# Upper-triangle entries of per-batch Gram matrices of 64 feature vectors

A Trainium2 kernel in raw Bass, and a series of changes to it. Each change is traced through the code, then its result is given.

The kernel takes 2048 batches in 128 units of 16: the sync engine loads a unit into one of eight `x_sb` slots, the tensor engine transposes it into `xt_ps`, the scalar engine copies it to `xt_sb`, and 16 matmuls write eight pairs of 64×64 Gram matrices into `gram_ps`. After every four units the vector engine transposes 32×32 blocks of `gram_ps` into `square`, and for every two such groups 33 copies pack the upper-triangle rows into a slot of `upper` and `lower`. The scalar engine's queue then stores that slot with four DMAs, each adding 16 to `stored[s]`. The sync, tensor, scalar and vector engines run `body(0)` with a Python integer, then `Fori(1, TURNS)` with a register for turns 1 to 7, and the tensor, scalar and vector engines finish with tail calls that pass the integer `TURNS - 1`. Counting semaphores order every hand-over and every reuse of a slot, and waits that would concern unused slots are left out by Python tests when the program is built.

## The reference

~~~python
import numpy as np
import jax
import jax.numpy as jnp
def _softmax(x, axis=-1):
    return jax.nn.softmax(x, axis=axis)
def _gelu(x):
    return jax.nn.gelu(x, approximate=True)
def _silu(x):
    return jax.nn.silu(x)
def _sigmoid(x):
    return jax.nn.sigmoid(x)
def _layernorm(x, axis=-1, eps=1e-05):
    m = jnp.mean(x, axis=axis, keepdims=True)
    v = jnp.var(x, axis=axis, keepdims=True)
    return (x - m) / jnp.sqrt(v + eps)
def _scatter_add(tgt, idx, src, axis=0):
    return tgt.at[idx].add(src)
def _segment_sum(src, seg, n):
    return jax.ops.segment_sum(src, seg, n)
kernel_name = 'mk_rec_standalone_d1_rec_r8_6679c5'
def setup_inputs(seed: int=0):
    np.random.seed(seed)
    _w = jnp.asarray
    def _rec_inputs():
        import jax
        import jax.numpy as jnp
        _rk = jax.random.key(seed)
        r_x = 0.00021031 + 1.00007 * jax.random.normal(jax.random.fold_in(_rk, 1), (2048, 64, 128), jnp.float32)
        return r_x
    r_x = _rec_inputs()
    def _L0_rec_setup():
        import jax, jax.numpy as jnp
        import numpy as np
        NUM_FEATURES = 64
        _IU, _JU = np.triu_indices(NUM_FEATURES, k=1)
        key = jax.random.key(seed)
        x = jax.random.normal(key, (512, NUM_FEATURES, 128), dtype=jnp.float32)
        return {'x': x}
    _L0_rec_all = _L0_rec_setup()
    _L0_rec_in = {k: v for k, v in _L0_rec_all.items() if k in ()}
    del _L0_rec_all
    return {'r_x': r_x}
def reference(r_x):
    import jax
    import jax.numpy as jnp
    def _L0_rec_ref(x):
        import jax, jax.numpy as jnp
        import numpy as np
        NUM_FEATURES = 64
        _IU, _JU = np.triu_indices(NUM_FEATURES, k=1)
        gram = jnp.einsum('bfd,bgd->bfg', x, x)
        return gram[:, _IU, _JU]
    y = _L0_rec_ref(r_x)
    return y
_drawn_inputs = setup_inputs
def setup_inputs(seed=0):
    import zlib
    import numpy as np
    out = dict(_drawn_inputs(seed))
    spreads = {}
    factors = {}
    for name, (base, spread) in spreads.items():
        noise = np.random.default_rng([zlib.crc32(name.encode()), seed]).standard_normal(out[name].shape)
        drawn = base * np.exp(spread * noise) if base else spread * noise
        out[name] = jnp.asarray(drawn.astype(out[name].dtype))
    for name, factor in factors.items():
        out[name] = (out[name] * factor).astype(out[name].dtype)
    return out
~~~

## The kernel

This version passes the check below.

~~~python
def build(nc, x, out):
    import concourse.mybir as mybir
    from contextlib import ExitStack
    fp32 = mybir.dt.float32
    ALU = mybir.AluOpType
    P = 128
    BLK = 32
    B, F, D = x.shape
    NOUT = out.shape[1]
    FPP = 8
    UB = P * FPP // F
    PAIRS = UB // 2
    UNITS = B // UB
    GU = BLK // PAIRS
    GROUPS = UNITS // GU
    SG = 2
    STORES = GROUPS // SG
    SU = SG * GU
    HF = F // 2
    XS, TS, XTS, QS = 8, 2, 4, 2
    BODY = 2 * SU
    TURNS = UNITS // BODY
    GB = BODY // GU
    SB = BODY // SU
    N0 = sum(F - 1 - i for i in range(HF))
    N1 = NOUT - N0
    PIECES = [(half, i, 2) for i in range(0, HF - 2, 2) for half in (0, 1)]
    PIECES += [(0, HF - 2, 1), (1, HF - 2, 1), (0, HF - 1, 1)]
    x_units = x.rearrange("(u b) (g t) d -> u (b g) (t d)", b=UB, t=FPP)
    out_turns = out.rearrange("(a g b h) n -> a h b g n", g=GB, b=BLK, h=2)
    with ExitStack() as ctx:
        def sb(name, shape):
            return ctx.enter_context(nc.sbuf_tensor(name, shape, fp32))
        def sem(name):
            return ctx.enter_context(nc.semaphore(name))
        x_sb = sb("x_sb", [P, XS, FPP * D])
        xt_sb = sb("xt_sb", [P, XTS, UB * F])
        square = sb("square", [P, QS, SG, HF * F])
        upper = sb("upper", [P, QS, SG, N0])
        lower = sb("lower", [P, QS, SG, N1])
        ident = sb("ident", [P, P])
        xt_ps = ctx.enter_context(nc.psum_tensor("xt_ps", [P, TS, FPP, P], fp32))
        gram_ps = ctx.enter_context(nc.psum_tensor("gram_ps", [P, BLK, F], fp32))
        ident_zeroed = sem("ident_zeroed")
        ident_ready = sem("ident_ready")
        loaded = [sem(f"loaded{s}") for s in range(XS)]
        transposed = sem("transposed")
        moved = sem("moved")
        grams = sem("grams")
        swapped = sem("swapped")
        packed = sem("packed")
        stored = [sem(f"stored{s}") for s in range(QS)]
        block = ctx.enter_context(nc.Block())
        def first(turn):
            return isinstance(turn, int) and turn == 0
        def turns(eng, body):
            body(0)
            with eng.Fori(1, TURNS) as turn:
                body(turn)
        @block.gpsimd
        def _(pool):
            nc.gpsimd.memset(ident[:, :], 0.0).then_inc(ident_zeroed, 1)
            pool.wait_ge(ident_zeroed, 1)
            nc.gpsimd.affine_select(out=ident[:, :], in_=ident[:, :], compare_op=ALU.not_equal, fill=1.0,
                                    base=0, pattern=[[-1, P]], channel_multiplier=1).then_inc(ident_ready, 1)
        @block.sync
        def _(sp):
            def body(turn):
                for k in range(BODY):
                    if not (first(turn) and k < XS):
                        sp.wait_ge(transposed, turn * BODY + k - XS + 1)
                    sp.dma_start(x_sb[:, k % XS, :], x_units[turn * BODY + k]).then_inc(loaded[k % XS], 16)
            turns(sp, body)
        @block.tensor
        def _(pe):
            def transpose_unit(turn, k):
                pe.wait_ge(loaded[k % XS], 16 * (turn * (BODY // XS) + k // XS + 1))
                if not (first(turn) and k < TS):
                    pe.wait_ge(moved, turn * BODY + k - TS + 1)
                for t in range(FPP):
                    last = nc.tensor.transpose(xt_ps[:, k % TS, t, :], x_sb[:, k % XS, t * D:(t + 1) * D],
                                               ident[:, :])
                last.then_inc(transposed, 1)
            def gram_unit(turn, k):
                pe.wait_ge(moved, turn * BODY + k + 1)
                if k % GU == 0 and not (first(turn) and turn * BODY + k < GU):
                    pe.wait_ge(swapped, turn * GB + k // GU)
                for m in range(PAIRS):
                    pair = k % GU * PAIRS + m
                    for h in range(2):
                        xb = xt_sb[:, k % XTS, (2 * m + h) * F:(2 * m + h + 1) * F]
                        last = nc.tensor.matmul(gram_ps[h * F:(h + 1) * F, pair, :], xb, xb, start=True, stop=True)
                last.then_inc(grams, 1)
            def body(turn):
                for k in range(BODY):
                    transpose_unit(turn, k)
                    if k > 0:
                        gram_unit(turn, k - 1)
                    elif not first(turn):
                        gram_unit(turn - 1, BODY - 1)
            pe.wait_ge(ident_ready, 1)
            turns(pe, body)
            gram_unit(TURNS - 1, BODY - 1)
        @block.scalar
        def _(act):
            def move_unit(turn, k):
                act.wait_ge(transposed, turn * BODY + k + 1)
                if not (first(turn) and turn * BODY + k < XTS):
                    act.wait_ge(grams, turn * BODY + k - XTS + 1)
                nc.scalar.copy(xt_sb[:, k % XTS, :].rearrange("d (c t) -> d t c", t=FPP),
                               xt_ps[:, k % TS, :, :]).then_inc(moved, 1)
            def store(turn, s):
                act.wait_ge(packed, (turn * SB + s + 1) * len(PIECES))
                for h in range(2):
                    for half, rows, cols in ((0, upper, slice(0, N0)), (1, lower, slice(N0, NOUT))):
                        p0 = h * F + half * HF
                        n = cols.stop - cols.start
                        dst = out_turns[turn, h, :, s * SG:(s + 1) * SG, cols]
                        act.dma_start(dst, rows[p0:p0 + BLK, s, :, 0:n]).then_inc(stored[s], 16)
            def body(turn):
                for k in range(BODY):
                    move_unit(turn, k)
                    if k % SU == SU // 2 and not first(turn):
                        store(turn - 1, k // SU)
            turns(act, body)
            for s in range(SB):
                store(TURNS - 1, s)
            for s in range(QS):
                act.wait_ge(stored[s], TURNS * 64)
        @block.vector
        def _(dve):
            def swap_group(turn, g):
                dve.wait_ge(grams, (turn * GB + g + 1) * GU)
                s, a = g // SG % QS, g % SG
                if a == 0 and not first(turn):
                    dve.wait_ge(packed, (turn * SB + s - 1) * len(PIECES))
                nc.vector.transpose(square[:, s, a, :].rearrange("p (i j) -> p j i", j=F),
                                    gram_ps[:, :, :].rearrange("p b j -> p j b")).then_inc(swapped, 1)
            def pack(turn, s, part, parts):
                if part == 0:
                    dve.wait_ge(swapped, (turn * SB + s + 1) * SG)
                    if not first(turn):
                        dve.wait_ge(stored[s], turn * 64)
                for n_piece in range(part * len(PIECES) // parts, (part + 1) * len(PIECES) // parts):
                    half, i, count = PIECES[n_piece]
                    rows, j0 = ((upper, 0), (lower, HF))[half]
                    done = (turn * SB + s) * len(PIECES) + n_piece - 1
                    if not (first(turn) and done <= 0):
                        dve.wait_ge(packed, done)
                    n = F - 1 - j0 - i
                    at = sum(F - 1 - j0 - r for r in range(i))
                    start = i * F + j0 + i + 1
                    if count == 1:
                        src = square[:, s, :, start:start + n]
                        dst = rows[:, s, :, at:at + n]
                    else:
                        src = square[:, s, :, start:start + 2 * (F + 1)].rearrange("p a (r j) -> p a r j", r=2)[:, :, :, 0:n]
                        dst = rows[:, s, :, at:at + 2 * n].rearrange("p a (r j) -> p a r j", r=2)
                    nc.vector.tensor_copy(dst, src).then_inc(packed, 1)
            def body(turn):
                for s in range(SB):
                    for a in range(SG):
                        swap_group(turn, s * SG + a)
                        if s > 0:
                            pack(turn, s - 1, a, SG)
                        elif not first(turn):
                            pack(turn - 1, SB - 1, a, SG)
            turns(dve, body)
            pack(TURNS - 1, SB - 1, 0, 1)
_IN = "r_x"
def kernel(**inputs):
    import numpy as np
    import concourse.bacc as bacc
    from concourse import mybir
    from concourse.bass_utils import run_bass_kernel_spmd
    a = np.ascontiguousarray(inputs[_IN])
    batches, features, _ = a.shape
    nc = bacc.Bacc("TRN2", target_bir_lowering=False, num_devices=1)
    x = nc.dram_tensor("x", a.shape, mybir.dt.float32, kind="ExternalInput").ap()
    out = nc.dram_tensor("out", (batches, features * (features - 1) // 2), mybir.dt.float32,
                         kind="ExternalOutput").ap()
    build(nc, x, out)
    r = run_bass_kernel_spmd(nc, [{"x": a}], core_ids=[0])
    return r.results[0]["out"]
~~~

## The check

Each version is built for the chip and then run in the instruction-level simulator with its race detector on. The run must end, and the outputs must be finite and agree with the reference within bounds. A version can fail by a data race (a PSUM bank conflict among them), a semaphore race, a deadlock, NaN or inf, wrong values, a read of memory that it has not written, or a refusal by the build. The simulator fills memory that was never written with NaN and refuses most reads of bytes that still belong to an earlier tile.

## Change 1, to the kernel above

~~~diff
--- before.py
+++ after.py
@@ -27,7 +27,7 @@
     PIECES = [(half, i, 2) for i in range(0, HF - 2, 2) for half in (0, 1)]
     PIECES += [(0, HF - 2, 1), (1, HF - 2, 1), (0, HF - 1, 1)]
     x_units = x.rearrange("(u b) (g t) d -> u (b g) (t d)", b=UB, t=FPP)
-    out_turns = out.rearrange("(a g b h) n -> a h b g n", g=GB, b=BLK, h=2)
+    out_rows = out.rearrange("(g b h) n -> h b g n", b=BLK, h=2)
     with ExitStack() as ctx:
         def sb(name, shape):
             return ctx.enter_context(nc.sbuf_tensor(name, shape, fp32))
@@ -51,8 +51,6 @@
         packed = sem("packed")
         stored = [sem(f"stored{s}") for s in range(QS)]
         block = ctx.enter_context(nc.Block())
-        def first(turn):
-            return isinstance(turn, int) and turn == 0
         def turns(eng, body):
             body(0)
             with eng.Fori(1, TURNS) as turn:
@@ -67,7 +65,7 @@
         def _(sp):
             def body(turn):
                 for k in range(BODY):
-                    if not (first(turn) and k < XS):
+                    if not (isinstance(turn, int) and k < XS):
                         sp.wait_ge(transposed, turn * BODY + k - XS + 1)
                     sp.dma_start(x_sb[:, k % XS, :], x_units[turn * BODY + k]).then_inc(loaded[k % XS], 16)
             turns(sp, body)
@@ -75,7 +73,7 @@
         def _(pe):
             def transpose_unit(turn, k):
                 pe.wait_ge(loaded[k % XS], 16 * (turn * (BODY // XS) + k // XS + 1))
-                if not (first(turn) and k < TS):
+                if not (isinstance(turn, int) and k < TS):
                     pe.wait_ge(moved, turn * BODY + k - TS + 1)
                 for t in range(FPP):
                     last = nc.tensor.transpose(xt_ps[:, k % TS, t, :], x_sb[:, k % XS, t * D:(t + 1) * D],
@@ -83,7 +81,7 @@
                 last.then_inc(transposed, 1)
             def gram_unit(turn, k):
                 pe.wait_ge(moved, turn * BODY + k + 1)
-                if k % GU == 0 and not (first(turn) and turn * BODY + k < GU):
+                if k % GU == 0 and not (isinstance(turn, int) and turn * BODY + k < GU):
                     pe.wait_ge(swapped, turn * GB + k // GU)
                 for m in range(PAIRS):
                     pair = k % GU * PAIRS + m
@@ -96,7 +94,7 @@
                     transpose_unit(turn, k)
                     if k > 0:
                         gram_unit(turn, k - 1)
-                    elif not first(turn):
+                    elif not isinstance(turn, int):
                         gram_unit(turn - 1, BODY - 1)
             pe.wait_ge(ident_ready, 1)
             turns(pe, body)
@@ -105,7 +103,7 @@
         def _(act):
             def move_unit(turn, k):
                 act.wait_ge(transposed, turn * BODY + k + 1)
-                if not (first(turn) and turn * BODY + k < XTS):
+                if not (isinstance(turn, int) and turn * BODY + k < XTS):
                     act.wait_ge(grams, turn * BODY + k - XTS + 1)
                 nc.scalar.copy(xt_sb[:, k % XTS, :].rearrange("d (c t) -> d t c", t=FPP),
                                xt_ps[:, k % TS, :, :]).then_inc(moved, 1)
@@ -115,12 +113,17 @@
                     for half, rows, cols in ((0, upper, slice(0, N0)), (1, lower, slice(N0, NOUT))):
                         p0 = h * F + half * HF
                         n = cols.stop - cols.start
-                        dst = out_turns[turn, h, :, s * SG:(s + 1) * SG, cols]
+                        first = (turn * SB + s) * SG
+                        if isinstance(turn, int):
+                            dst = out_rows[h, :, first:first + SG, cols]
+                        else:
+                            dst = out_turns[turn, h, :, s * SG:(s + 1) * SG, cols]
                         act.dma_start(dst, rows[p0:p0 + BLK, s, :, 0:n]).then_inc(stored[s], 16)
+            out_turns = out.rearrange("(a g b h) n -> a h b g n", g=GB, b=BLK, h=2)
             def body(turn):
                 for k in range(BODY):
                     move_unit(turn, k)
-                    if k % SU == SU // 2 and not first(turn):
+                    if k % SU == SU // 2 and not isinstance(turn, int):
                         store(turn - 1, k // SU)
             turns(act, body)
             for s in range(SB):
@@ -132,20 +135,20 @@
             def swap_group(turn, g):
                 dve.wait_ge(grams, (turn * GB + g + 1) * GU)
                 s, a = g // SG % QS, g % SG
-                if a == 0 and not first(turn):
+                if a == 0 and not isinstance(turn, int):
                     dve.wait_ge(packed, (turn * SB + s - 1) * len(PIECES))
                 nc.vector.transpose(square[:, s, a, :].rearrange("p (i j) -> p j i", j=F),
                                     gram_ps[:, :, :].rearrange("p b j -> p j b")).then_inc(swapped, 1)
             def pack(turn, s, part, parts):
                 if part == 0:
                     dve.wait_ge(swapped, (turn * SB + s + 1) * SG)
-                    if not first(turn):
+                    if not isinstance(turn, int):
                         dve.wait_ge(stored[s], turn * 64)
                 for n_piece in range(part * len(PIECES) // parts, (part + 1) * len(PIECES) // parts):
                     half, i, count = PIECES[n_piece]
                     rows, j0 = ((upper, 0), (lower, HF))[half]
                     done = (turn * SB + s) * len(PIECES) + n_piece - 1
-                    if not (first(turn) and done <= 0):
+                    if not (isinstance(turn, int) and done <= 0):
                         dve.wait_ge(packed, done)
                     n = F - 1 - j0 - i
                     at = sum(F - 1 - j0 - r for r in range(i))
@@ -163,7 +166,7 @@
                         swap_group(turn, s * SG + a)
                         if s > 0:
                             pack(turn, s - 1, a, SG)
-                        elif not first(turn):
+                        elif not isinstance(turn, int):
                             pack(turn - 1, SB - 1, a, SG)
             turns(dve, body)
             pack(TURNS - 1, SB - 1, 0, 1)
~~~

The change tests `isinstance(turn, int)` wherever `first(turn)` stood, drops that helper, and has `store` address `out` through `out_rows` when `turn` is an integer. Two things are to be checked: whether every `pack` call that rewrites a used slot of `upper` and `lower` is ordered after that slot's earlier stores complete, and whether `out_rows` names the same rows as `out_turns` for the stores after the loop.

`pack` gets an integer `turn` from `body(0)`, where slot 0 is unused, and from `pack(TURNS - 1, SB - 1, 0, 1)` after the loop, where `turn` is 7 and `s` is 1. There `isinstance(turn, int)` is true, so `dve.wait_ge(stored[s], turn * 64)`, a wait for 448, is not emitted. The vector engine's latest wait on `stored[1]` is for 6 × 64 = 384, from `pack(turn - 1, SB - 1, a, SG)` in trip 7. Four DMAs of 16 make 64 a turn, so 384 covers turns 0 to 5.

`store(6, 1)` is issued in trip 7 at `k` = 12 and reads `upper[:, 1]`, which piece 0 of the last pack rewrites. The remaining waits, on `swapped` and `packed`, count vector instructions. The Trainium skill's page "DMA: Bandwidth & Descriptors" lets only the full semaphore count show that a transfer has finished.

`out_rows` maps to row `64g + 2b + h` with `g` from `4 * turn + 2 * s`; `out_turns` gives `256 * turn` + 64g + 2b + h with `g` from `2 * s`. The rows agree, but the write to `upper` races with the store's read.

Verdict: it fails with a data race.

Result: the version failed with a data race.

~~~text
RaceCondition: Single-core race (core 0)
WRITE(upper) without proper synchronization with prior op READ(upper) that updates stored1 to 400, but this WRITE only waited on stored1 >= 384. The prior op is SDMA packets on HWDGE queue of Activation (qActDynamicHW) engines 0,1,2,3,4,5,6,7,8,9,10,11,12,13,14,15 (#52 on engine 0).
Prior Instruction I-1331 : ACT DMACopy out=[dt.float32@out_set:R[Activation_tmp_1329][[4032, 32], [129024, 2], [1, 1520]], R64[Activation_bcreg1_lo:Activation_bcreg1_hi]] in=[dt.float32@upper_set+3040:[[6080, 32], [1520, 2], [1, 1520]], R64[Activation_bcreg1_lo:Activation_bcreg1_hi]] queue=qActDynamicHW mode=Copy oob_is_err=True cce_op=AluOpType.bypass single_packet=False ant_dge_precooked=True  update:S[stored1]+=16
[cut]
~~~

## Change 2, to the kernel above

~~~diff
--- before.py
+++ after.py
@@ -83,7 +83,7 @@
                 last.then_inc(transposed, 1)
             def gram_unit(turn, k):
                 pe.wait_ge(moved, turn * BODY + k + 1)
-                if k % GU == 0 and not (first(turn) and turn * BODY + k < GU):
+                if k % GU == 0 and not (isinstance(turn, int) and turn * BODY + k < GU):
                     pe.wait_ge(swapped, turn * GB + k // GU)
                 for m in range(PAIRS):
                     pair = k % GU * PAIRS + m
@@ -96,7 +96,7 @@
                     transpose_unit(turn, k)
                     if k > 0:
                         gram_unit(turn, k - 1)
-                    elif not first(turn):
+                    elif not isinstance(turn, int):
                         gram_unit(turn - 1, BODY - 1)
             pe.wait_ge(ident_ready, 1)
             turns(pe, body)
@@ -105,7 +105,7 @@
         def _(act):
             def move_unit(turn, k):
                 act.wait_ge(transposed, turn * BODY + k + 1)
-                if not (first(turn) and turn * BODY + k < XTS):
+                if not (isinstance(turn, int) and turn * BODY + k < XTS):
                     act.wait_ge(grams, turn * BODY + k - XTS + 1)
                 nc.scalar.copy(xt_sb[:, k % XTS, :].rearrange("d (c t) -> d t c", t=FPP),
                                xt_ps[:, k % TS, :, :]).then_inc(moved, 1)
~~~

The change tests `isinstance(turn, int)` instead of `first(turn)` in `gram_unit`, in the tensor engine's `body` and in `move_unit`. Two things are to be checked: whether the `gram_unit` call after the loop still has every wait on `moved` and `swapped` that it needs, and whether `move_unit` omits its wait on `grams` only for the first `XTS` units, whose `xt_sb` slots are unused.

`gram_unit(TURNS - 1, BODY - 1)` is `gram_unit(7, 15)`. Its `pe.wait_ge(moved, turn * BODY + k + 1)` stands outside any guard and asks for 128, the full count of moved units. Since 15 % 4 is 3, `k % GU == 0` is false and the call emits no wait on `swapped` under either test. Units 12 to 15 of turn 7 share one group, and unit 12 already waited on the same queue for `swapped` at 7 × 4 + 3 = 31, so the previous group had left `gram_ps`. In turn 0 only `k` = 0 skips, on an empty `gram_ps`.

`move_unit` is called only from `body`, with 0 or the loop register, so an integer means turn 0. Then `turn * BODY + k < XTS` holds for `k` = 0 to 3, four unused slots. Unit n otherwise waits for `grams` at n − 3, which counts unit n − 4, the slot's previous reader. `last.then_inc(grams, 1)` sits on the sixteenth matmul, and the Trainium skill's page "TensorE: Matmul & The Clock Gate" states that matmuls complete in program order.

Verdict: it passes the check.

Result: the version passed the check.

## Change 3, to the kernel above

~~~diff
--- before.py
+++ after.py
@@ -67,7 +67,7 @@
         def _(sp):
             def body(turn):
                 for k in range(BODY):
-                    if not (first(turn) and k < XS):
+                    if not (isinstance(turn, int) and k < XS):
                         sp.wait_ge(transposed, turn * BODY + k - XS + 1)
                     sp.dma_start(x_sb[:, k % XS, :], x_units[turn * BODY + k]).then_inc(loaded[k % XS], 16)
             turns(sp, body)
@@ -75,7 +75,7 @@
         def _(pe):
             def transpose_unit(turn, k):
                 pe.wait_ge(loaded[k % XS], 16 * (turn * (BODY // XS) + k // XS + 1))
-                if not (first(turn) and k < TS):
+                if not (isinstance(turn, int) and k < TS):
                     pe.wait_ge(moved, turn * BODY + k - TS + 1)
                 for t in range(FPP):
                     last = nc.tensor.transpose(xt_ps[:, k % TS, t, :], x_sb[:, k % XS, t * D:(t + 1) * D],
~~~

The change tests `isinstance(turn, int)` instead of `first(turn)` where the sync engine guards its wait on `transposed` and `transpose_unit` guards its wait on `moved`. Two things are to be checked: whether every load that refills an `x_sb` slot waits until that slot's previous unit is transposed, and whether every `transpose_unit` call that reuses an `xt_ps` slot waits until `move_unit` has emptied it.

The sync engine's `body` is passed 0 by `body(0)` and the loop register by `Fori(1, TURNS)`, and it has no call after the loop. `isinstance(turn, int)` is therefore true in turn 0 alone, and with `k < XS` it omits the wait for units 0 to 7, which fill eight empty `x_sb` slots. Every later unit n waits for `transposed` at n − 7: unit 8 asks for 1, and unit 16 asks for 9. That count includes unit n − 8, the previous unit of the slot because 16 is a multiple of 8. The increment rides on the last of eight transposes, which finish in program order, so the slot has been read.

`transpose_unit` is called only inside the tensor engine's `body`; the call after the loop is a `gram_unit`. Its guard skips units 0 and 1, the two empty `xt_ps` slots. Unit n then waits for `moved` at n − 1, which counts the copy of unit n − 2 from the same slot. That increment is attached to `nc.scalar.copy` itself, so the slot is empty before it is rewritten.

Verdict: it passes the check.

Result: the version passed the check.

## Change 4, on top of change 2

~~~diff
--- before.py
+++ after.py
@@ -27,7 +27,7 @@
     PIECES = [(half, i, 2) for i in range(0, HF - 2, 2) for half in (0, 1)]
     PIECES += [(0, HF - 2, 1), (1, HF - 2, 1), (0, HF - 1, 1)]
     x_units = x.rearrange("(u b) (g t) d -> u (b g) (t d)", b=UB, t=FPP)
-    out_turns = out.rearrange("(a g b h) n -> a h b g n", g=GB, b=BLK, h=2)
+    out_rows = out.rearrange("(g b h) n -> h b g n", b=BLK, h=2)
     with ExitStack() as ctx:
         def sb(name, shape):
             return ctx.enter_context(nc.sbuf_tensor(name, shape, fp32))
@@ -51,8 +51,6 @@
         packed = sem("packed")
         stored = [sem(f"stored{s}") for s in range(QS)]
         block = ctx.enter_context(nc.Block())
-        def first(turn):
-            return isinstance(turn, int) and turn == 0
         def turns(eng, body):
             body(0)
             with eng.Fori(1, TURNS) as turn:
@@ -67,7 +65,7 @@
         def _(sp):
             def body(turn):
                 for k in range(BODY):
-                    if not (first(turn) and k < XS):
+                    if not (isinstance(turn, int) and k < XS):
                         sp.wait_ge(transposed, turn * BODY + k - XS + 1)
                     sp.dma_start(x_sb[:, k % XS, :], x_units[turn * BODY + k]).then_inc(loaded[k % XS], 16)
             turns(sp, body)
@@ -75,7 +73,7 @@
         def _(pe):
             def transpose_unit(turn, k):
                 pe.wait_ge(loaded[k % XS], 16 * (turn * (BODY // XS) + k // XS + 1))
-                if not (first(turn) and k < TS):
+                if not (isinstance(turn, int) and k < TS):
                     pe.wait_ge(moved, turn * BODY + k - TS + 1)
                 for t in range(FPP):
                     last = nc.tensor.transpose(xt_ps[:, k % TS, t, :], x_sb[:, k % XS, t * D:(t + 1) * D],
@@ -115,12 +113,17 @@
                     for half, rows, cols in ((0, upper, slice(0, N0)), (1, lower, slice(N0, NOUT))):
                         p0 = h * F + half * HF
                         n = cols.stop - cols.start
-                        dst = out_turns[turn, h, :, s * SG:(s + 1) * SG, cols]
+                        first = (turn * SB + s) * SG
+                        if isinstance(turn, int):
+                            dst = out_rows[h, :, first:first + SG, cols]
+                        else:
+                            dst = out_turns[turn, h, :, s * SG:(s + 1) * SG, cols]
                         act.dma_start(dst, rows[p0:p0 + BLK, s, :, 0:n]).then_inc(stored[s], 16)
+            out_turns = out.rearrange("(a g b h) n -> a h b g n", g=GB, b=BLK, h=2)
             def body(turn):
                 for k in range(BODY):
                     move_unit(turn, k)
-                    if k % SU == SU // 2 and not first(turn):
+                    if k % SU == SU // 2 and not isinstance(turn, int):
                         store(turn - 1, k // SU)
             turns(act, body)
             for s in range(SB):
@@ -132,20 +135,18 @@
             def swap_group(turn, g):
                 dve.wait_ge(grams, (turn * GB + g + 1) * GU)
                 s, a = g // SG % QS, g % SG
-                if a == 0 and not first(turn):
-                    dve.wait_ge(packed, (turn * SB + s - 1) * len(PIECES))
                 nc.vector.transpose(square[:, s, a, :].rearrange("p (i j) -> p j i", j=F),
                                     gram_ps[:, :, :].rearrange("p b j -> p j b")).then_inc(swapped, 1)
             def pack(turn, s, part, parts):
                 if part == 0:
                     dve.wait_ge(swapped, (turn * SB + s + 1) * SG)
-                    if not first(turn):
+                    if not isinstance(turn, int):
                         dve.wait_ge(stored[s], turn * 64)
                 for n_piece in range(part * len(PIECES) // parts, (part + 1) * len(PIECES) // parts):
                     half, i, count = PIECES[n_piece]
                     rows, j0 = ((upper, 0), (lower, HF))[half]
                     done = (turn * SB + s) * len(PIECES) + n_piece - 1
-                    if not (first(turn) and done <= 0):
+                    if not (isinstance(turn, int) and done <= 0):
                         dve.wait_ge(packed, done)
                     n = F - 1 - j0 - i
                     at = sum(F - 1 - j0 - r for r in range(i))
@@ -163,7 +164,7 @@
                         swap_group(turn, s * SG + a)
                         if s > 0:
                             pack(turn, s - 1, a, SG)
-                        elif not first(turn):
+                        elif not isinstance(turn, int):
                             pack(turn - 1, SB - 1, a, SG)
             turns(dve, body)
             pack(TURNS - 1, SB - 1, 0, 1)
~~~

The change replaces the remaining `first(turn)` tests with `isinstance(turn, int)`, adds `out_rows` for integer-turn stores, and deletes the wait on `packed` in `swap_group`. Two things are to be checked: whether each `swap_group` write to `square` stays ordered after the `pack` copies that read that slot, and whether every `pack` call reusing a slot of `upper` and `lower` follows completion of that slot's earlier stores.

In `body(0)` the 33 copies of store 0 read `square` slot 0: pieces 0 to 15 run after the third swap and pieces 16 to 32 after the fourth. Each piece from 2 on waits for `packed` at `n_piece - 1`, so piece 32 asks for 31, which proves pieces 0 to 30 finished. The next vector instruction is `swap_group(1, 0)`, which writes `square[:, 0, 0, :]`. With its wait on `packed` deleted it waits only for `grams` at 20. Gram units 16 to 19 need `swapped` at 4, and the fourth swap is issued ahead of pieces 16 to 32, so that count says nothing about pieces 31 and 32.

Both pieces read the slot being overwritten. The Trainium skill's page "VectorE: DVE Perf Modes" calls the gap between Vector instructions a start-to-start delay, not a data fence, so queue order does not close this.

`pack(TURNS - 1, SB - 1, 0, 1)` holds a second fault: with `turn` the integer 7 it omits the wait for `stored[1]` at 448. It lies after the loop, while `swap_group(1, 0)` opens the first trip, so the race on `square` is met first.

Verdict: it fails with a data race.

Result: the version failed with a data race.

~~~text
RaceCondition: Single-core race (core 0)
WRITE(square) without proper synchronization with prior op READ(square) which is DVE instruction #36, but this WRITE is only synchronized with DVE instructions through #35.
Prior Instruction I-1448 : DVE TensorCopy wait:S[packed]>=30 out=[dt.float32@lower_set+495:[[1984, 128], [496, 2]]] in=[dt.float32@square_set+1983:[[8192, 128], [2048, 2]]]  update:S[packed]++1
Current Instruction I-1463 : DVE StreamTranspose wait:S[grams]>=R[DVE_tmp_1460] out=[dt.float32@square_set:[[8192, 128], [1, 64], [64, 32]]] in=[dt.float32@gram_ps_set:[[2048, 128], [1, 64], [64, 32]]]  update:S[swapped]++1
~~~
